# A change to a kernel

A Trainium2 kernel in raw Bass. Each change is traced through the code before it is run; then its result is given, and at the end why.

## The inputs

The reference program's inputs, by name, type and shape:

~~~text
L0_attn_hidden_states: float32 [1, 1024, 512]
L0_attn_Wq: float32 [4096, 512]
L0_attn_bq: float32 [4096]
L0_attn_Wk: float32 [1024, 512]
L0_attn_bk: float32 [1024]
L0_attn_Wv: float32 [1024, 512]
L0_attn_bv: float32 [1024]
L0_attn_Wo: float32 [512, 4096]
L0_attn_M: float32 [8, 128, 128]
L0_attn_z: float32 [8, 128]
L0_ffn_ln_w: float32 [512]
L0_ffn_gate_w: float32 [1792, 512]
L0_ffn_up_w: float32 [1792, 512]
L0_ffn_down_w: float32 [512, 1792]
L1_attn_Wqkv: float32 [512, 544]
L1_attn_Wo: float32 [512, 512]
L1_ffn_base_W: float32 [512, 512]
L1_ffn_gate_W: float32 [28, 512]
L1_ffn_lora_A: float32 [28, 8, 512]
L1_ffn_lora_B: float32 [28, 512, 8]
~~~

## The kernel

This version passes the check below. Parts that the changes do not touch are left out, as marked.

~~~python
from contextlib import ExitStack
import numpy as np
import concourse.bass as bass
from concourse import mybir
F32 = mybir.dt.float32
F32R = mybir.dt.float32r
BF16 = mybir.dt.bfloat16
U32 = mybir.dt.uint32
ALU = mybir.AluOpType
ACT = mybir.ActivationFunctionType
X = mybir.AxisListType.X
P = 128
S = 1024
HID = 512
NT = S // P
# ... lines 16 to 20 left out
INNER = 1792
NJ = INNER // P
RMS_EPS = 1e-5
HALF = 4
# ... lines 25 to 33 left out
STK = 64
# ... lines 35 to 123 left out
        for step, after, place in (("turn0", 0, 4), ("norm0", 1, 2), ("turn1", 1, 4), ("norm1", 2, 2), ("turn2", 2, 4),
                                   ("high", 3, 1), ("low", 3, 3), ("project0", 4, 0), ("project1", 4, 1),
                                   ("project2", 4, 2), ("project3", 4, 3), ("stats", 5, 1), ("apply", 6, 0)):
            slots[enter[t] + after][4][place].append((t, step))
        for step, after, place in (("stats3", -1, 1), ("norm3", 0, 0), ("turn3", 0, 4), ("high3", 1, 1), ("low3", 1, 3)):
# ... lines 129 to 131 left out
def build(nc, A, out):
    ctx = ExitStack()
    with ctx:
# ... lines 135 to 160 left out
        shift_t = sb("shift_t", [STK, 2, P], F32R)
# ... lines 162 to 207 left out
        silu = at("silu", c_at, 58, [P, 2, HALF * P])
        hid = at("hid", c_at, 62, [P, 2, HALF * P])
        hid_hi = at("hid_hi", c_at, 66, [P, 2, HALF * P], F32R)
        hid_lo = at("hid_lo", c_at, 70, [P, 2, HALF * P], F32R)
# ... lines 212 to 215 left out
        qs = at("qs", c_at, 106, [P, 2, H1, STK], F32R)
        qt = at("qt", c_at, 0, [P, PAIRS, S], F32R)
        kt = at("kt", c_at, 64, [P, 2, S], F32R)
        ks = at("ks", c_at, 72, [P, 2, 2, STK], F32R)
# ... lines 220 to 232 left out
        psum = ctx.enter_context(nc.psum_tensor("psum", [P, 8, BANK], F32))
        TR = [psum[:, b, :] for b in (6, 7, 6, 4)]
        Q0, SIGT, Y0 = psum[:, 0:2, :], psum[:, 2:4, :], [psum[:, 4, :], psum[:, 5, :]]
        GATE, UP, Y1 = psum[:, 0, :], psum[:, 1, :], psum[:, 2:6, :]
        QP, KVP, STKT = [psum[:, 0, :], psum[:, 1, :]], psum[:, 7, 0:2 * D1], [psum[:, 4, :], psum[:, 5, :]]
# ... lines 238 to 249 left out
        pre_var, pre_rstd, nx_ready, tr_done, nt_hi_ready, nt_ready = (
            sems(n, PHASES) for n in ("pre_var", "pre_rstd", "nx_ready", "tr_done", "nt_hi_ready", "nt_ready"))
        nx_unscaled = sem("nx_unscaled")
        y_done, post_var, post_rstd, delta_ready, x_ready = (
            sems(n, PHASES) for n in ("y_done", "post_var", "post_rstd", "delta_ready", "x_ready"))
# ... lines 255 to 262 left out
        wf_hi_ready, wf_ready, g_done, u_done, silu_ready, hid_f_ready, hid_hi_ready, hid_ready, down_done = map(
            sem, ("wf_hi_ready", "wf_ready", "g_done", "u_done", "silu_ready", "hid_f_ready", "hid_hi_ready",
                  "hid_ready", "down_done"))
# ... lines 266 to 268 left out
        qkv_done, q_hi_ready, k_hi_ready, v_ready, qs_ready, ks_ready, pads_ready, qs_bias = map(
            sem, ("qkv_done", "q_hi_ready", "k_hi_ready", "v_ready", "qs_ready", "ks_ready", "pads_ready", "qs_bias"))
        ktr_done, kt_ready, qtr_done, qt_act, qt_dve = map(sem, ("ktr_done", "kt_ready", "qtr_done", "qt_act", "qt_dve"))
# ... lines 272 to 292 left out
        def cols(t):
            return slice(t * P, (t + 1) * P)
        def tile_transpose(p, t):
            if p in (1, 2):
                return mt_hi[:, :, cols(t)], mt_lo[:, :, cols(t)]
            if p == 3:
                return qt[:, 0:KC, cols(t)], qt[:, KC:2 * KC, cols(t)]
            return nt_hi[:, t % 2], nt_lo[:, t % 2]
        def delta_of(p, t):
            if p == 1 and t % HALF >= 2:
                return nx[:, 1, t % 2, :]
            return (delta3 if p == 3 else delta)[:, t % 2, :]
        def f32(ap):
            return ap.bitcast(F32)
        block = ctx.enter_context(nc.Block())
        @block.sync
        def _(sp):
# ... lines 310 to 329 left out
            for c in range(2 * NJ):
# ... lines 331 to 335 left out
                sp.dma_start(wf_raw[:, c % RAW_BUFS, :], A["wf"][c % NJ]).then_inc(wf_in[c % RAW_BUFS], 16)
                if c == 4:
                    sp.wait_ge(y_done[0], NT)
                    sp.dma_start(wkv_raw[:], A["wkv"]).then_inc(wkv_in, 16)
                    sp.dma_start(qbias[:].rearrange("p t h b -> p t (h b)"), A["c_qbias"]).then_inc(tab_in, 16)
            for t in range(NT):
                sp.wait_ge(shift_t_ready, t + 1)
                for p in range(2):
                    for part in range(2):
                        row = STK * p + BIAS_ROWS - 2 + part
                        src = (2 * p + part) * PAIRS
                        sp.dma_start(f32(qt[row:row + 1, :, cols(t)]), f32(shift_t[src:src + PAIRS, t % 2, :]))\
                          .then_inc(shift_in[t % 2], 16)
                if t == 1:
                    sp.wait_ge(qs_bias, 2 * NT)
                    sp.wait_ge(ktr_done, NT)
# ... lines 352 to 364 left out
            for t in range(NT):
                sp.wait_ge(x_ready[3], t + 1)
                sp.dma_start(out[0, cols(t), :], x[:, t, :]).then_inc(out_sem, 16)
            sp.wait_ge(out_sem, 16 * NT)
        @block.vector
        def _(dve):
# ... lines 371 to 375 left out
            def stats(kind, i, src, ready):
                link(dve.bn_stats(bn[:, kind, i, :], src))
                link(dve.bn_aggr(mv[:, kind, i, :], bn[:, kind, i, :]))
                v = mv[:, kind, i, 1:2]
                if kind == 0 and i // NT == 1:
                    ins = dve.tensor_scalar(ve[:, kind, i:i + 1], v, 1.0 + RMS_EPS, LN_EPS * RMS_EPS, ALU.mult, ALU.add)
                else:
                    ins = dve.tensor_scalar(ve[:, kind, i:i + 1], v, LN_EPS, None, ALU.add)
                ins.then_inc(ready, 1)
            def pre_stats(p, t):
                if p == 0:
                    dve.wait_ge(x_in[t], 16)
                else:
                    dve.wait_ge(x_ready[p - 1], t + 1)
                stats(0, p * NT + t, x[:, t, :], pre_var[p])
            def pre_norm(p, t):
                i = p * NT + t
                dve.wait_ge(pre_rstd[p], t + 1)
                if t >= 2:
                    dve.wait_ge(tr_done[p], t - 1)
                dve.tensor_scalar(nx[:, int(p == 1), t % 2, :], x[:, t, :], mv[:, 0, i, 0:1], rstd[:, 0, i:i + 1],
                                  ALU.subtract, ALU.mult).then_inc(nx_unscaled if p == 1 else nx_ready[p], 1)
            def pre_lo(p, t):
                hi, lo = tile_transpose(p, t)
                dve.wait_ge(nt_hi_ready[p], t + 1)
# ... lines 401 to 407 stand in the diff
                dve.tensor_tensor(wq_lo[:, k, :], wq_raw[:, k, :], f32(wq_hi[:, k, :]), ALU.subtract)\
                   .then_inc(wq_ready, 1)
            def wo_sum(h):
                dve.wait_ge(wo0_in[h % WO_BUFS], 16 * (h // WO_BUFS + 1))
                if h >= 2:
                    dve.wait_ge(wsum_lo_ready, h - 1)
                dve.tensor_reduce(wsum[:, 0], wo0_raw[:, h % WO_BUFS].rearrange("p g n -> p n g"), X, ALU.add)\
                   .then_inc(wsum_ready[0], 1)
            def wo_low(h):
                dve.wait_ge(wsum_hi_ready, h + 1)
                if h >= 2:
                    dve.wait_ge(mw_done, h - 1)
                dve.tensor_tensor(wsum_lo[:, h % 2], wsum[:, h % 2], f32(wsum_hi[:, h % 2]), ALU.subtract)\
                   .then_inc(wsum_lo_ready, 1)
            def mw_low(h):
                dve.wait_ge(mw_hi_ready, h + 1)
                dve.tensor_tensor(mw_lo[:, h, :], Y0[h % 2], f32(mw_hi[:, h, :]), ALU.subtract).then_inc(mw_ready, 1)
            def q_bias(t):
                dve.wait_ge(q0_done, t + 1)
                if t == 0:
                    dve.wait_ge(bz_in, 32)
                if t:
                    dve.wait_ge(q0_exp, t)
                    dve.wait_ge(q0_relu, t)
# ... lines 432 to 442 left out
                dve.reciprocal(den[:, t, 2, :], den[:, t, 1, :]).then_inc(den_ready, 1)
            def sig_low(t):
                dve.wait_ge(sigt_hi_ready, t + 1)
                dve.tensor_tensor(sigt_lo[:], SIGT.rearrange("p a (h n) -> p (a h) n", h=H0 // 2), f32(sigt_hi[:]),
                                  ALU.subtract).then_inc(sigt_ready, 1)
            def hidden(c):
                dve.wait_ge(silu_ready, c + 1)
                dve.wait_ge(u_done, c + 1)
                if c >= 2:
                    dve.wait_ge(hid_ready, c - 1)
                dve.tensor_tensor(hid[:, c % 2, :], silu[:, c % 2, :], UP, ALU.mult).then_inc(hid_f_ready, 1)
            def hidden_low(c):
                dve.wait_ge(hid_hi_ready, c + 1)
                dve.tensor_tensor(hid_lo[:, c % 2, :], hid[:, c % 2, :], f32(hid_hi[:, c % 2, :]), ALU.subtract)\
                   .then_inc(hid_ready, 1)
            pre_stats(0, 0)
            pre_norm(0, 0)
            pre_stats(0, 1)
            wq_low(0)
            pre_lo(0, 0)
            pre_norm(0, 1)
            for k in range(1, KC):
                wq_low(k)
            pre_lo(0, 1)
# ... lines 467 to 480 stand in the diff
                        wo_sum(h)
                for h in range(first, min(first + 2, last)):
                    wo_low(h)
                if first + 2 < last and first % 2 == 0:
                    wo_sum(first + 2)
                if i == 0:
                    dve.wait_ge(mask_in, 16)
                    dve.tensor_copy(masks[:], mask_raw[:]).then_inc(mask_ready, 1)
                if i < NT:
                    q_bias(i)
                if i + 2 < NT:
                    pre_norm(0, i + 2)
                if i < NT:
                    sigma(i)
                for h in range(first, last):
                    mw_low(h)
                    if h + 2 < last:
                        wo_low(h + 2)
                if 2 <= i:
                    post_stats(0, i - 2, Y0[i % 2])
                if 3 <= i:
                    pre_lo(1, i - 3)
                if i + 2 < NT:
                    pre_lo(0, i + 2)
                if i < NT:
                    denominator(i)
            def y1(t):
                return Y1[:, t % HALF, :]
# ... lines 509 to 525 stand in the diff
                if 0 <= turned + 2 < HALF:
# ... lines 527 to 534 stand in the diff
                dve.scalar_tensor_tensor(s[:, :, QLO:QLO + D1], QP[t % 2].rearrange("p (h d) -> p h d", d=D1), SCALE,
                                         f32(s[:, :, QHI:QHI + D1]), ALU.mult, ALU.subtract).then_inc(qs_ready, 1)
            def k_low(t):
                dve.wait_ge(k_hi_ready, t + 1)
                for r in range(2):
                    ins = dve.tensor_tensor(ks[:, t % 2, r, QHI + D1:QLO], KVP[:, 0:D1],
                                            f32(ks[:, t % 2, r, QHI:QHI + D1]), ALU.subtract)
                    ins.then_inc(ks_ready, 1)
            def q_turned(t):
                for g in (1, 3):
                    dve.wait_ge(qtr_done, 4 * t + g + 1)
                    dve.tensor_copy(qt[:, 4 * g:4 * g + 4, cols(t)],
                                    STKT[g % 2].rearrange("p (j n) -> p j n", j=4)).then_inc(qt_dve, 1)
            def row_maxima(t, n):
                b = t % 2
                use = s1_base[t] + n
                if n < len(pieces[t]):
                    q, j, nh, k0, kw, part = pieces[t][n]
                    dve.wait_ge(s1_done, use + 1)
                    if n == 0 and t >= 2:
                        dve.wait_ge(shift_ready, t - 1)
                    dve.tensor_reduce(rowmax[:, b, part, q, j:j + nh],
                                      s1_bank(use)[:, 0:nh * kw].rearrange("p (h k) -> p h k", h=nh), X, ALU.max)\
                       .then_inc(s1_read, 1)
                    if n < len(pieces[t]) - 1:
                        return
                    dve.wait_ge(s1_read, use + 1)
                    m = rowmax[:, b, 0, :]
                    if (t + 1) * P > BANK:
                        link(dve.tensor_tensor(wshift[:, b, 0, :], rowmax[:, b, 0, :], rowmax[:, b, 1, :], ALU.max))
                        m = wshift[:, b, 0, :]
                    link(dve.tensor_tensor(wshift[:, b, 1, :], w0[:, t, :], m, ALU.subtract))
                    w = wshift[:, b, 1, :]
                    link(dve.tensor_copy(shift[:, b, :, 0, :].bitcast(F32R), w))
                    dve.tensor_tensor(shift[:, b, :, 1, :], w, shift[:, b, :, 0, :], ALU.subtract)\
                       .then_inc(shift_ready, 1)
                else:
                    dve.wait_ge(s1_done, use + 1)
                    if t >= 2:
                        dve.wait_ge(shift_in[b], 64 * (t // 2))
                    dve.tensor_copy(shift_t[:, b, :], s1_bank(use)[0:STK, 0:P]).then_inc(s1_read, 1)
# ... lines 576 to 592 stand in the diff
                if step in ("norm0", "norm1"):
                    q = int(step == "norm1")
                    dve.wait_ge(bg_o, 2 * t + q + 1)
                    o = BG.rearrange("p (i g v) -> p i g v", i=4, g=4)
                    r = rsum[:, t % 2, q, :].rearrange("p (i g) -> p i g", i=4)
                    link(dve.reciprocal(r, o[:, :, :, D1]))
                    to = attn.rearrange("p (g i q d) -> p i g q d", g=4, i=4, q=2)[:, :, :, q, :]
                    dve.tensor_tensor(to, o[:, :, :, 0:D1], r.unsqueeze(3).broadcast_to([P, 4, 4, D1]), ALU.mult)\
                       .then_inc(bg_o_read, 1)
                elif step == "low":
                    dve.wait_ge(at_hi_ready, t + 1)
                    dve.tensor_tensor(at_lo, BG.rearrange("p (k n) -> p k n", k=KC), f32(at_hi), ALU.subtract)\
                       .then_inc(bg_a_read, 1)
                elif step == "stats":
                    post_stats(2, t, BG)
                elif step == "stats3":
                    pre_stats(3, t)
                elif step == "norm3":
                    pre_norm(3, t)
                elif step == "low3":
                    pre_lo(3, t)
            def gates(t):
                dve.wait_ge(l3_done, t + 1)
                l = logit[:, t % 2, :]
                link(dve.tensor_copy(l, L3[t % 2][:, 0:NE]))
# ... lines 618 to 661 left out
        def _(act):
            def split_hi(dst, src, sem_, scale=1.0):
                act.activation(dst, src, ACT.Copy, scale=scale).then_inc(sem_, 1)
            def pre_hi(p, t):
                hi, _ = tile_transpose(p, t)
                act.wait_ge(tr_done[p], t + 1)
                if p == 0 and t >= 2:
                    act.wait_ge(q0_done, t - 1)
                split_hi(hi, TR[p].rearrange("p (k n) -> p k n", k=KC), nt_hi_ready[p])
            def post_apply(p, t, y):
                i = p * NT + t
                act.wait_ge(post_rstd[p], t + 1)
                if p == 1:
                    if t >= HALF:
                        act.wait_ge(x_ready[p], t - HALF + 1)
                elif t >= 2:
                    act.wait_ge(x_ready[p], t - 1)
                act.activation(delta_of(p, t), y, ACT.Identity, bias=mv[:, 1, i, 0:1],
                               scale=rstd[:, 1, i:i + 1]).then_inc(delta_ready[p], 1)
            act.wait_ge(wq_in[0], 16)
            split_hi(wq_hi[:, 0, :], wq_raw[:, 0, :], wq_hi_ready)
            pre_hi(0, 0)
# ... lines 684 to 686 left out
            pre_hi(0, 1)
            act.wait_ge(m_in, 16)
            split_hi(m_hi[:], m_raw[:], m_hi_ready)
            def sig_high(t):
                act.wait_ge(sigt_done, t + 1)
                if t:
                    act.wait_ge(y_done[0], t)
                split_hi(sigt_hi[:], SIGT.rearrange("p a (h n) -> p (a h) n", h=H0 // 2), sigt_hi_ready)
            def weight_hi(c):
                act.wait_ge(wf_in[c % RAW_BUFS], 16 * (c // RAW_BUFS + 1))
                if c >= WBUFS:
                    act.wait_ge(down_done, c - WBUFS + 1)
# ... lines 699 to 706 left out
            for i in range(NT + 2):
                if 2 <= i:
                    sig_high(i - 2)
                if 1 <= i <= NT:
                    act.wait_ge(den_ready, i)
                    for h in range(H0):
                        w = slice(h * D0, (h + 1) * D0)
                        s = sig[:, (i - 1) % 2, w]
                        ins = act.activation(s, s, ACT.Copy, scale=den[:, i - 1, 2, h:h + 1])
                    ins.then_inc(sig_scaled, 1)
                first, last = (HEADS_AT[i], HEADS_AT[i + 1]) if i < 3 else (0, 0)
                def wsum_high(h):
                    act.wait_ge(wsum_ready[h % 2], h // 2 + 1)
                    if h >= 2:
                        act.wait_ge(mw_done, h - 1)
                    split_hi(wsum_hi[:, h % 2], wsum[:, h % 2], wsum_hi_ready)
                for h in range(first, min(first + 2, last)):
                    wsum_high(h)
                if i < NT:
                    act.wait_ge(q0_ready, i + 1)
                    if i:
                        act.wait_ge(sig_ready, i)
                    act.activation(e0[:], q0[:], ACT.Exp).then_inc(q0_exp, 1)
                    act.activation(q0[:], q0[:], ACT.Relu).then_inc(q0_relu, 1)
                for h in range(first, last):
                    act.wait_ge(mw_done, h + 1)
                    split_hi(mw_hi[:, h, :], Y0[h % 2], mw_hi_ready)
                    if h + 2 < last:
# ... lines 735 to 741 stand in the diff
                if i + 2 < NT:
                    pre_hi(0, i + 2)
                if 2 <= i:
                    post_apply(0, i - 2, Y0[i % 2])
                if i == NT:
                    weight_hi(1)
# ... lines 748 to 755 stand in the diff
                    pre_hi(2, c - NJ - 4)
                act.wait_ge(hid_f_ready, c + 1)
# ... lines 758 to 763 stand in the diff
                if c == NJ:
                    for t in range(HALF):
                        post_apply(1, t, Y1[:, t, :])
# ... lines 767 to 782 stand in the diff
                    act.activation(vals[:, t, 0:D1], KVP[:, D1:2 * D1], ACT.Copy).then_inc(v_ready, 1)
                    act.activation(kk[:, :, QHI:QHI + D1], KVP[:, 0:D1].unsqueeze(1).broadcast_to([P, 2, D1]), ACT.Copy)\
                       .then_inc(act_step, 1)
# ... lines 786 to 791 stand in the diff
                                       STKT[g % 2].rearrange("p (j n) -> p j n", j=4), ACT.Copy).then_inc(qt_act, 1)
                if t < NT:
                    s = qs[:, t % 2, :, :]
                    if t >= 2:
                        act.wait_ge(qtr_done, 4 * (t - 1))
                    q = QP[t % 2].rearrange("p (h d) -> p h d", d=D1)
# ... lines 798 to 805 stand in the diff
                    if t:
                        act.wait_ge(bg_o, 2 * t)
                    act.activation(o_sb[:], PV, ACT.Copy).then_inc(o_read, 1)
                elif step == "high":
                    act.wait_ge(bg_a, t + 1)
                    if t:
                        act.wait_ge(y_done[2], t)
                    split_hi(at_hi, BG.rearrange("p (k n) -> p k n", k=KC), at_hi_ready)
                elif step == "apply":
                    post_apply(2, t, BG)
                elif step == "high3":
                    pre_hi(3, t)
            def experts(e):
                i = e // 2
                if e % 2 == 0:
                    if i < NT:
                        act.wait_ge(gap_ready, i + 1)
                        act.activation(prob[:, i, 1:2], prob[:, i, 0:1], ACT.Exp).then_inc(gap_exp, 1)
                else:
                    if 1 <= i <= NT:
                        t = i - 1
                        act.wait_ge(ht_done, t + 1)
                        if t >= 2:
                            act.wait_ge(y_done[3], t - 1)
                        split_hi(ht_hi[:, t % 2], HT[0:ER // 2, :].rearrange("p (c n) -> p c n", c=2), ht_hi_ready)
# ... lines 831 to 847 left out
        def _(pool):
# ... lines 849 to 871 left out
            def add(p, t):
                pool.wait_ge(delta_ready[p], t + 1)
# ... lines 874 to 876 left out
            pool.memset(vals[:, :, D1:D1 + 1], 1.0).then_inc(pads_ready, 1)
            pre_scale(0, 0)
            pre_scale(0, 1)
            def weight_lo(c):
                pool.wait_ge(wf_hi_ready, c + 1)
                b, r = c % WBUFS, c % RAW_BUFS
                pool.tensor_tensor(wf_lo[:, b, :], wf_raw[:, r, :], f32(wf_hi[:, b, :]), ALU.subtract)\
                    .then_inc(wf_ready, 1)
            def wo_sum(h):
                b = h % WO_BUFS
                pool.wait_ge(wo0_in[b], 16 * (h // WO_BUFS + 1))
                w = wo0_raw[:, b]
                pool.tensor_tensor(w[:, 0:2], w[:, 0:2], w[:, 2:4], ALU.add).then_inc(wo_half, 1)
                pool.wait_ge(wo_half, h // 2 + 1)
                if h >= 2:
                    pool.wait_ge(wsum_lo_ready, h - 1)
                pool.tensor_tensor(wsum[:, 1], w[:, 0], w[:, 1], ALU.add).then_inc(wsum_ready[1], 1)
            pool.wait_ge(m_hi_ready, 1)
            pool.tensor_tensor(m_lo[:], m_raw[:], f32(m_hi[:]), ALU.subtract).then_inc(m_ready, 1)
            for i in range(NT + 2):
                for h in range(HEADS_AT[min(i, 3)], HEADS_AT[min(i + 1, 3)]):
                    if h % 2:
                        wo_sum(h)
                if 3 <= i:
                    pre_scale(1, i - 3)
                if i + 2 < NT:
                    pre_scale(0, i + 2)
                if 3 <= i:
                    weigh(i - 3)
                if i < NT:
                    pool.wait_ge(sig_ready, i + 1)
# ... lines 908 to 920 stand in the diff
                    weigh(NT - 1)
                if c >= 2:
                    weight_lo(c)
                if c == NJ + 1:
                    for t in range(HALF):
                        post_scale(1, t)
                if 0 <= c - NJ - 2 < HALF:
                    add(1, c - NJ - 2)
                if 9 <= c < 9 + KC:
                    k = c - 9
                    pool.wait_ge(wkv_hi_ready, k + 1)
                    pool.tensor_tensor(wkv_lo[:, k], wkv_raw[:, k], f32(wkv_hi[:, k]), ALU.subtract)\
                        .then_inc(wkv_ready, 1)
                if c == 9 + KC:
                    pool.memset(f32(qs[:, :, :, QLO + D1:STK]), 0.0).then_inc(pads_ready, 1)
                if 0 <= c - NJ - 4 < HALF:
                    pre_scale(2, c - NJ - 4)
# ... lines 938 to 943 stand in the diff
                add(1, t)
            for t in range(NT):
                b = t % 2
                if t >= 2:
                    pool.wait_ge(qtr_done, 4 * (t - 1))
                    pool.wait_ge(ktr_done, t - 1)
                if t == 0:
                    pool.wait_ge(tab_in, 64)
                pool.tensor_copy(qs[:, b, :, 0:BIAS_ROWS], qbias[:, t]).then_inc(qs_bias, 1)
                pool.tensor_copy(ks[:, b, :, 0:BIAS_ROWS],
                                 kbias[:, t, :].unsqueeze(1).broadcast_to([P, 2, BIAS_ROWS])).then_inc(qs_bias, 1)
                if 1 <= t <= HALF:
                    pre_scale(2, t + HALF - 1)
            pool.wait_ge(wo1_in, 16)
            pool.wait_ge(qkv_done, NT)
            pool.tensor_copy(wo1_hi[:], wo1_raw[:]).then_inc(wo1_hi_ready, 1)
            pool.wait_ge(wo1_hi_ready, 1)
            pool.tensor_tensor(wo1_lo[:], wo1_raw[:], f32(wo1_hi[:]), ALU.subtract).then_inc(wo1_ready, 1)
            def expert_weights(k):
                pool.wait_ge(we_in[k % 2], 16 * (k // 2 + 1))
                pool.tensor_copy(we_hi[:, k, :], we_raw[:, k % 2, :]).then_inc(we_hi_ready, 1)
                pool.wait_ge(we_hi_ready, k + 1)
                pool.tensor_tensor(we_lo[:, k, :], we_raw[:, k % 2, :], f32(we_hi[:, k, :]), ALU.subtract)\
                    .then_inc(we_ready, 1)
# ... lines 968 to 989 left out
        def _(pe):
# ... lines 991 to 994 left out
            def turn(dst, src):
                return pe.transpose(dst, src, ident[:])
            def pre_turn(p, t):
                pe.wait_ge(nx_ready[p], t + 1)
                if t:
                    pe.wait_ge(nt_ready[p], t)
                for k in range(KC):
                    ins = turn(TR[p][:, k * P:(k + 1) * P], nx[:, int(p == 1), t % 2, k * P:(k + 1) * P])
                ins.then_inc(tr_done[p], 1)
            def gate_up(c, part):
                b = c % WBUFS
                tok = slice(c // NJ * HALF * P, (c // NJ + 1) * HALF * P)
                pe.wait_ge(wf_ready, c + 1)
                if c % NJ == 0:
                    pe.wait_ge(nt_ready[1], HALF * (c // NJ + 1))
                dst, start, free, done = ((GATE, GW, silu_ready, g_done), (UP, UW, hid_f_ready, u_done))[part]
                if c:
                    pe.wait_ge(free, c)
                else:
                    pe.wait_ge(q0_ready, NT)
                for k in range(KC):
                    w = slice(start + k * P, start + (k + 1) * P)
                    pe.matmul(dst, wf_hi[:, b, w], mt_hi[:, k, tok], start=(k == 0), stop=False)
                    pe.matmul(dst, wf_hi[:, b, w], mt_lo[:, k, tok], start=False, stop=False)
                    ins = pe.matmul(dst, wf_lo[:, b, w], mt_hi[:, k, tok], start=False, stop=(k == KC - 1))
                ins.then_inc(done, 1)
            pe.wait_ge(id_in, 16)
            pre_turn(0, 0)
            pre_turn(0, 1)
            for i in range(NT + 2):
                if i < NT:
                    pe.wait_ge(nt_ready[0], i + 1)
                    if i:
                        pe.wait_ge(q0_ready, i)
                    for n in range(2):
                        for k in range(KC):
                            if i == 0 and n == 0:
                                pe.wait_ge(wq_ready, k + 1)
                            w = slice(n * HID, (n + 1) * HID)
                            ins = product(Q0[:, n, :], nt_hi[:, i % 2, k], nt_lo[:, i % 2, k],
                                          wq_hi[:, k, w], wq_lo[:, k, w], k == 0, k == KC - 1)
                    ins.then_inc(q0_done, 1)
                if i < 3:
                    if i == 0:
                        pe.wait_ge(m_ready, 1)
                    for h in range(HEADS_AT[i], HEADS_AT[i + 1]):
                        pe.wait_ge(wsum_lo_ready, h + 1)
                        if h >= 2:
# ... lines 1043 to 1053 stand in the diff
                    if t == 0:
                        pe.wait_ge(mw_ready, H0)
                    if t >= 2:
                        pe.wait_ge(delta_ready[0], t - 1)
                    for h in range(H0):
                        ins = product(Y0[t % 2], sigt_hi[:, h], sigt_lo[:, h], mw_hi[:, h], mw_lo[:, h],
                                      h == 0, h == H0 - 1)
                    ins.then_inc(y_done[0], 1)
                if 3 <= i:
                    pre_turn(1, i - 3)
                if i + 2 < NT:
                    pre_turn(0, i + 2)
                if 1 <= i <= NT:
                    t = i - 1
                    pe.wait_ge(sig_scaled, t + 1)
                    if t:
                        pe.wait_ge(sigt_ready, t)
# ... lines 1071 to 1078 stand in the diff
                w = slice(DW, DW + HID)
                for m in range(HALF):
                    if c == NJ:
# ... lines 1082 to 1102 stand in the diff
                dst = s1_bank(use)
                if use >= s1_base[2] + S1_BUFS:
                    pe.wait_ge(s1_read, use - S1_BUFS + 1)
                elif use >= s1_base[2]:
                    pe.wait_ge(s1_read, s1_base[2])
                elif use >= 2:
                    pe.wait_ge(s1_read, use - 1)
                if n == len(pieces[t]):
                    pe.wait_ge(shift_ready, t + 1)
                    pe.transpose(dst[0:STK, 0:P], shift[:, t % 2].rearrange("p q s j -> p (q s j)"), ident[:])\
                      .then_inc(s1_done, 1)
                    return
                q, j, nh, k0, kw, part = pieces[t][n]
                diagonal = k0 + kw == (t + 1) * P
                for i in range(nh):
                    ins = pe.matmul(dst[:, i * kw:(i + 1) * kw], qt[:, j + i, cols(t)], kt[:, q, k0:k0 + kw],
                                    start=(i == 0), stop=not diagonal, skip_group_check=True)
                if diagonal:
                    ins = pe.matmul(dst[:, 0:nh * kw].rearrange("p (h k) -> p h k", h=nh)[:, :, kw - P:kw],
                                    masks[:, 0, :], masks[:, 1, :].unsqueeze(1).broadcast_to([P, nh, P]),
                                    start=False, stop=True, skip_group_check=True)
                ins.then_inc(s1_done, 1)
# ... lines 1125 to 1138 stand in the diff
                        pe.wait_ge(qs_ready, t - 1)
                    if t:
                        pe.wait_ge(v_ready, t)
                    for dst, w in ((QP[t % 2], slice(0, HID)), (KVP, slice(HID, HID + 2 * D1))):
                        for k in range(KC):
                            ins = product(dst, mt_hi[:, k, cols(t)], mt_lo[:, k, cols(t)], wkv_hi[:, k, w], wkv_lo[:, k, w],
# ... lines 1145 to 1154 stand in the diff
                            pe.wait_ge(qt_act, 2 * u + 1)
                        if g == 3:
                            pe.wait_ge(qt_dve, 2 * u + 1)
                        for j in range(4):
                            pair = 4 * g + j
# ... lines 1160 to 1167 stand in the diff
                    last = early[t][-1][0]
                    pe.wait_ge(qt_act, 2 * (last + 1))
                    pe.wait_ge(qt_dve, 2 * (last + 1))
                for item in early[t]:
                    s1_item(*item)
            def s2_piece(use, t, kb, p, g):
                dst = s2_bank(use)
                if use < last_use + 2:
                    if use >= S2_BUFS:
                        pe.wait_ge(p_ready, use - S2_BUFS + 1)
                elif use < last_use + 4:
                    pe.wait_ge(s1_read, s1_base[NT - 1] + len(pieces[NT - 1]) + 1)
                else:
                    pe.wait_ge(p_ready, use - 4 + 1)
                diagonal = kb == t
                ins = pe.matmul(dst, kt[:, p, cols(kb)], qt[:, 4 * g:4 * g + 4, cols(t)],
                                start=True, stop=not diagonal, skip_group_check=True)
                if diagonal:
                    ins = pe.matmul(dst, masks[:, 0, :], masks[:, 2, :].unsqueeze(1).broadcast_to([P, 4, P]),
                                    start=False, stop=True, skip_group_check=True)
                ins.then_inc(s2_done, 1)
            def values(batch, t, kb, p):
                pe.wait_ge(p_ready, 4 * batch + 4)
                if kb == 0 and p == 0 and t:
                    pe.wait_ge(o_read, t)
# ... lines 1193 to 1197 left out
            def back(t, step):
                if step in ("turn0", "turn1"):
                    q = int(step == "turn1")
                    if q == 0:
                        pe.wait_ge(o_read, t + 1)
                        if t:
                            pe.wait_ge(delta_ready[2], t)
                        if turned3_before[t]:
                            pe.wait_ge(nt_ready[3], turned3_before[t])
                    else:
                        pe.wait_ge(bg_o_read, 2 * t + 1)
                    for i in range(4):
                        ins = turn(BG[:, i * P:(i + 1) * P], o_sb[:, q, i * P:(i + 1) * P])
                    ins.then_inc(bg_o, 1)
                elif step == "turn2":
                    pe.wait_ge(bg_o_read, 2 * t + 2)
                    for k in range(KC):
                        ins = turn(BG[:, k * P:(k + 1) * P], attn[:, k * P:(k + 1) * P])
                    ins.then_inc(bg_a, 1)
                elif step[:-1] == "project":
# ... lines 1218 to 1223 left out
                    if k == KC - 1:
                        ins.then_inc(y_done[2], 1)
                elif step == "turn3":
                    pe.wait_ge(delta_ready[2], projected_before[t])
                    pre_turn(3, t)
            def experts(e):
                i = e // 2
                if e % 2 == 0 and i < NT:
                    pe.wait_ge(nt_ready[3], i + 1)
# ... lines 1233 to 1241 left out
                    if i >= 4:
                        pe.wait_ge(delta_ready[3], i - 3)
                    for k in range(KC):
                        product(O3[i % 4], hi[:, k], lo[:, k], we_hi[:, k, 0:HID], we_lo[:, k, 0:HID], k == 0, False)
                if e % 2 and 2 <= i < NT + 2:
# ... lines 1247 to 1253 left out
                    ins.then_inc(y_done[3], 1)
                if e % 2 and 1 <= i <= NT:
# ... lines 1256 to 1259 left out
                    for c in range(2):
                        ins = turn(HT[0:ER // 2, c * P:(c + 1) * P], hs[:, t % 2, c * (ER // 2):(c + 1) * (ER // 2)])
                    ins.then_inc(ht_done, 1)
            pe.wait_ge(qt_act, 2 * NT)
# ... lines 1264 to 1284 left out
def layouts(i):
# ... lines 1286 to 1288 left out
    gate, up = (i[f"L0_ffn_{n}_w"].reshape(NJ, P, KC, P).transpose(0, 3, 2, 1).reshape(NJ, P, KC * P)
                for n in ("gate", "up"))
    down = i["L0_ffn_down_w"].T.reshape(NJ, P, HID)
# ... lines 1292 to 1319 left out
~~~

## The check

Each version is built for the chip and then run in the instruction-level simulator with its race detector on. The run must end, and the outputs must be finite and agree with the reference within bounds. A version can fail by a data race, a semaphore race, a deadlock, NaN or inf, wrong values, a read of memory that it has not written, or a refusal by the build. The simulator fills memory that was never written with NaN and refuses most reads of bytes that still belong to an earlier tile. The race detector takes semaphore waits and drains, with what follows from them, as order. Queue order serves between TensorE's matmuls and transposes, except in the row-tile case below; on another engine it does not order a compute instruction's write after an earlier compute instruction's read, whatever the distance. It also counts as data races, when nothing orders them, two engines on one PSUM bank and 32-partition quadrant, reads included; two matmuls from different row tiles of one tiling mode into one bank and quadrant; and two Pool instructions in which different Q7 cores both read or both write the same 16 partitions, the cores being counted from each operand's start partition. A wait on an engine's compute instruction covers its earlier compute instructions. Most reads of SBUF or PSUM bytes last written under another tensor's name are refused, padding included.

## Change 1, to the kernel above

~~~diff
--- before.py
+++ after.py
@@ -401,7 +401,7 @@
                 dve.tensor_tensor(lo, TR[p].rearrange("p (k n) -> p k n", k=KC), f32(hi), ALU.subtract)\
                    .then_inc(nt_ready[p], 1)
             def post_stats(p, t, y):
-                dve.wait_ge(y_done[p], t + 1 if p != 1 else t // HALF + 1)
+                dve.wait_ge(y_done[p], t + 1)
                 stats(1, p * NT + t, y, post_var[p])
             def wq_low(k):
                 dve.wait_ge(wq_hi_ready, k + 1)
@@ -467,14 +467,14 @@
             for i in range(NT + 2):
                 if 2 <= i:
                     sig_low(i - 2)
+                if i == NT + 1:
+                    hidden(0)
                 if 3 <= i:
                     pre_stats(1, i - 3)
                 if i + 2 < NT:
                     pre_stats(0, i + 2)
                 if 3 <= i:
                     pre_norm(1, i - 3)
-                if i == NT:
-                    hidden(0)
                 first, last = (HEADS_AT[i], HEADS_AT[i + 1]) if i < 3 else (0, 0)
                 for h in range(first, min(first + 2, last)):
                     if h % 2 == 0:
@@ -509,17 +509,17 @@
             hidden_low(0)
             for c in range(1, 2 * NJ):
                 turned = c - NJ - 4
+                hidden(c)
                 if c == 1:
                     pre_stats(1, NT - 1)
-                    pre_norm(1, NT - 1)
-                hidden(c)
-                if c == 1:
-                    pre_lo(1, NT - 1)
                 if 0 <= turned + 1 < HALF:
                     pre_norm(2, turned + 1)
                 if 0 <= turned < HALF:
                     pre_lo(2, turned)
                 hidden_low(c)
+                if c == 1:
+                    pre_norm(1, NT - 1)
+                    pre_lo(1, NT - 1)
                 if c == NJ:
                     for t in range(HALF):
                         post_stats(1, t, y1(t))
@@ -527,8 +527,6 @@
                     pre_stats(2, turned + 2)
             for t in range(HALF, NT):
                 post_stats(1, t, y1(t))
-            for p in range(2):
-                dve.memset(f32(kt[STK * (1 - p):STK * (2 - p), p, :]), 0.0).then_inc(pads_ready, 1)
             def q_low(t):
                 dve.wait_ge(q_hi_ready, t + 1)
                 s = qs[:, t % 2, :, :]
@@ -576,17 +574,18 @@
                     dve.wait_ge(s1_read, use + 1)
                     dve.sem_inc(shift_t_ready, 1)
             for t in range(NT + 1):
+                if 1 <= t <= HALF:
+                    pre_stats(2, t + HALF - 1)
+                if 2 <= t <= HALF + 1:
+                    pre_lo(2, t + HALF - 2)
                 if t < NT:
                     k_low(t)
                 if t >= 1:
                     q_turned(t - 1)
                 if 1 <= t <= HALF:
-                    pre_stats(2, t + HALF - 1)
+                    pre_norm(2, t + HALF - 1)
                 if t < NT:
                     q_low(t)
-                if 1 <= t <= HALF:
-                    pre_norm(2, t + HALF - 1)
-                    pre_lo(2, t + HALF - 1)
                 for item in early[t]:
                     row_maxima(*item)
             def back(t, step):
@@ -735,7 +734,7 @@
                         wsum_high(h + 2)
                 if i == NT - 1:
                     weight_hi(0)
-                if i == NT:
+                if i == NT + 1:
                     gate_silu(0)
                 if 3 <= i:
                     pre_hi(1, i - 3)
@@ -748,8 +747,6 @@
             for c in range(2 * NJ):
                 if c:
                     gate_silu(c)
-                if c == 1:
-                    pre_hi(1, NT - 1)
                 if c + 2 < 2 * NJ:
                     weight_hi(c + 2)
                 if 0 <= c - NJ - 4 < HALF:
@@ -758,6 +755,8 @@
                 if c >= 2:
                     act.wait_ge(down_done, c - 1)
                 split_hi(hid_hi[:, c % 2, :], hid[:, c % 2, :], hid_hi_ready)
+                if c == 1:
+                    pre_hi(1, NT - 1)
                 if 8 <= c < 8 + KC:
                     act.wait_ge(wkv_in, 16)
                     split_hi(wkv_hi[:, c - 8], wkv_raw[:, c - 8], wkv_hi_ready)
@@ -767,16 +766,12 @@
             for t in range(HALF, NT):
                 post_apply(1, t, Y1[:, t - HALF, :])
             for t in range(NT + 1):
-                if t >= 1:
-                    u = t - 1
-                    act.wait_ge(ktr_done, u + 1)
-                    for p in range(2):
-                        r = slice(STK * p, STK * (p + 1))
-                        act.activation(kt[r, p, cols(u)], STKT[0][r, 0:P], ACT.Copy).then_inc(kt_ready, 1)
+                if 2 <= t <= HALF + 1:
+                    pre_hi(2, t + HALF - 2)
                 if t < NT:
                     act.wait_ge(qkv_done, t + 1)
                     if t == 0:
-                        act.wait_ge(pads_ready, 5)
+                        act.wait_ge(pads_ready, 4)
                     if t >= 2:
                         act.wait_ge(ktr_done, t - 1)
                     kk = ks[:, t % 2, :, :]
@@ -786,6 +781,11 @@
                     act.activation(kk[:, :, QLO:QLO + D1], KVP[:, 0:D1].unsqueeze(1).broadcast_to([P, 2, D1]), ACT.Copy)\
                        .then_inc(k_hi_ready, 1)
                 if t >= 1:
+                    u = t - 1
+                    act.wait_ge(ktr_done, u + 1)
+                    for p in range(2):
+                        r = slice(STK * p, STK * (p + 1))
+                        act.activation(kt[r, p, cols(u)], TR[2][r, 0:P], ACT.Copy).then_inc(kt_ready, 1)
                     for g in (0, 2):
                         act.wait_ge(qtr_done, 4 * u + g + 1)
                         act.activation(qt[:, 4 * g:4 * g + 4, cols(u)],
@@ -798,8 +798,6 @@
                     act.activation(s[:, :, QHI:QHI + 2 * D1].rearrange("p h (r d) -> p h r d", r=2),
                                    q.unsqueeze(2).broadcast_to([P, H1, 2, D1]), ACT.Copy, scale=SCALE)\
                        .then_inc(q_hi_ready, 1)
-                if 1 <= t <= HALF:
-                    pre_hi(2, t + HALF - 1)
             def back(t, step):
                 if step == "copy":
                     act.wait_ge(pv_done, batch_base[t] + 2 * (t + 1))
@@ -908,13 +906,11 @@
                     if i:
                         pool.wait_ge(den_ready, i)
                     pool.tensor_tensor(prod[:], sig[:, i % 2, :], z_b[:], ALU.mult).then_inc(prod_ready, 1)
-                if i == NT - 1:
-                    weight_lo(0)
                 if 2 <= i:
                     post_scale(0, i - 2)
                     add(0, i - 2)
-                if i == NT:
-                    weight_lo(1)
+                if NT - 1 <= i <= NT:
+                    weight_lo(i - NT + 1)
             for c in range(2 * NJ):
                 if c == 1:
                     pre_scale(1, NT - 1)
@@ -938,6 +934,7 @@
             pool.wait_ge(hid_ready, 2 * NJ)
             pool.wait_ge(down_done, 2 * NJ)
             pool.memset(f32(ks[:, :, :, QLO + D1:STK]), 0.0).then_inc(pads_ready, 1)
+            pool.memset(f32(kt[:]), 0.0).then_inc(pads_ready, 1)
             for t in range(HALF, NT):
                 post_scale(1, t)
             for t in range(HALF, NT):
@@ -1043,11 +1040,6 @@
                             pe.wait_ge(mw_ready, h - 1)
                         product(Y0[h % 2], m_hi[:, h], m_lo[:, h], wsum_hi[:, h % 2], wsum_lo[:, h % 2], True, True)\
                             .then_inc(mw_done, 1)
-                if i == NT:
-                    gate_up(0, 0)
-                    gate_up(0, 1)
-                if i == NT + 1:
-                    gate_up(1, 0)
                 if 2 <= i:
                     t = i - 2
                     pe.wait_ge(sigt_ready, t + 1)
@@ -1071,8 +1063,9 @@
                     for h in range(H0):
                         ins = turn(SIGT[:, h // 4, (h % 4) * P:(h % 4 + 1) * P], sig[:, t % 2, h * D0:(h + 1) * D0])
                     ins.then_inc(sigt_done, 1)
-                if i == NT + 1:
-                    gate_up(1, 1)
+                if NT <= i:
+                    gate_up(i - NT, 0)
+                    gate_up(i - NT, 1)
             def down(c):
                 b, j = c % WBUFS, c % NJ
                 pe.wait_ge(hid_ready, c + 1)
@@ -1082,21 +1075,25 @@
                         pe.wait_ge(delta_ready[1], m + 1)
                     ins = product(Y1[:, m, :], hid_hi[:, c % 2, m * P:(m + 1) * P], hid_lo[:, c % 2, m * P:(m + 1) * P],
                                   wf_hi[:, b, w], wf_lo[:, b, w], j == 0, j == NJ - 1)
-                ins.then_inc(down_done, 1)
-                if j == NJ - 1:
-                    pe.wait_ge(down_done, c + 1)
-                    pe.sem_inc(y_done[1], 1)
+                    if j == NJ - 1:
+                        ins.then_inc(y_done[1], 1)
+                if j < NJ - 1:
+                    ins.then_inc(down_done, 1)
+                else:
+                    pe.wait_ge(y_done[1], HALF * (c // NJ + 1))
+                    pe.sem_inc(down_done, 1)
             for c in range(2 * NJ):
                 if c >= 2:
                     gate_up(c, 0)
                     gate_up(c, 1)
+                if 0 <= c - NJ - 4 < HALF:
+                    pre_turn(2, c - NJ - 4)
                 if c == 1:
                     pe.wait_ge(delta_ready[0], NT)
-                    pre_turn(1, NT - 1)
-                if 0 <= c - NJ - 4 < HALF:
-                    pre_turn(2, c - NJ - 4)
                 if c:
                     down(c - 1)
+                if c == 1:
+                    pre_turn(1, NT - 1)
             down(2 * NJ - 1)
             def s1_item(t, n):
                 use = s1_base[t] + n
@@ -1125,14 +1122,10 @@
             pe.wait_ge(wkv_ready, KC)
             for t in range(NT + 1):
                 u = t - 1
-                if u >= 0:
-                    if u == 0:
-                        pe.wait_ge(delta_ready[1], NT)
-                    else:
-                        pe.wait_ge(qt_act, 2 * u)
-                    pe.wait_ge(qs_bias, 2 * t)
-                    pe.wait_ge(ks_ready, 2 * t)
-                    turn(STKT[0][:, 0:P], f32(ks[:, u % 2].rearrange("p r c -> p (r c)"))).then_inc(ktr_done, 1)
+                if 2 <= t <= HALF + 1:
+                    if u:
+                        pe.wait_ge(kt_ready, 2 * u)
+                    pre_turn(2, t + HALF - 2)
                 if t < NT:
                     pe.wait_ge(nt_ready[2], t + 1)
                     if t >= 2:
@@ -1145,10 +1138,18 @@
                                           k == 0, k == KC - 1)
                     ins.then_inc(qkv_done, 1)
                 if u >= 0:
+                    pe.wait_ge(nt_ready[2], min(NT, max(HALF, u + HALF)))
+                    if u:
+                        pe.wait_ge(kt_ready, 2 * u)
+                    pe.wait_ge(qs_bias, 2 * t)
+                    pe.wait_ge(ks_ready, 2 * t)
+                    turn(TR[2][:, 0:P], f32(ks[:, u % 2].rearrange("p r c -> p (r c)"))).then_inc(ktr_done, 1)
                     pe.wait_ge(qs_ready, t)
                     for g in range(4):
-                        if g == 0:
-                            pe.wait_ge(kt_ready, 2 * (u + 1))
+                        if g == 0 and u == 0:
+                            pe.wait_ge(delta_ready[1], NT)
+                        if g == 0 and u:
+                            pe.wait_ge(qt_act, 2 * u)
                         if g == 1 and u:
                             pe.wait_ge(qt_dve, 2 * u)
                         if g == 2:
@@ -1160,8 +1161,6 @@
                             ins = turn(STKT[g % 2][:, j * P:(j + 1) * P],
                                        f32(qs[:, u % 2, 2 * pair:2 * pair + 2, :].rearrange("p q c -> p (q c)")))
                         ins.then_inc(qtr_done, 1)
-                if 1 <= t <= HALF:
-                    pre_turn(2, t + HALF - 1)
                 if early[t]:
                     pe.wait_ge(mask_ready, 1)
                     pe.wait_ge(delta_ready[1], NT)
~~~

### Trace

1. The hunks in the diff's order.
   - `post_stats`: the wait becomes `y_done[p] >= t+1` for p=1 too.
   - DVE: `hidden(0)` moves from i=NT to i=NT+1. For c=1, `hidden(1)` comes first and `pre_norm/pre_lo(1,7)` come last.
   - DVE: the two `kt` pad memsets go.
   - DVE QKV loop: `pre_stats`, `pre_lo` and `pre_norm` are shifted. `pre_lo(2, t+HALF-2)` now runs for t=2..5.
   - ACT: `gate_silu(0)` moves to NT+1 and `pre_hi(1,7)` moves after the c=1 split. The `kt` copies come later and read `TR[2]` (bank 6) instead of `STKT[0]` (bank 4). The `pads_ready` wait goes from 5 to 4, and `pre_hi(2,..)` is shifted.
   - Pool: `weight_lo(0/1)` come after `add`, and there is a new full `kt` memset.
   - PE: `gate_up(0)` and `gate_up(1)` are placed at the ends of i=8 and i=9. `down` increments `y_done[1]` per bank on its last j. `pre_turn(1,7)` comes after `down(0)`.
   - PE QKV loop: `pre_turn(2,..)` moves to the front, and the `ks` transpose moves from before the QKV products to after them, its waits with it.

2. `down` and `post_stats`. For j=13 each m does `ins.then_inc(y_done[1], 1)`, so the values run 1..4 in the first half and 5..8 in the second. PE then waits for `y_done[1]` at 4 or 8 and adds one to `down_done`, giving 14 or 28. `post_stats(1,0)` waits for 1 and reads bank 2 while PE may write bank 3. These are different banks. At c=NJ the bank reuse waits `delta_ready[1] >= m+1`. The counts agree.

3. Does the reordered FFN start deadlock? `gate_up(0)` at PE i=8 needs `wf_ready` 1 (Pool i=7), `nt_ready[1]` 4 (DVE i=6) and `q0_ready` 8. At i=9 DVE `hidden(0)` needs `u_done` 1 and `silu_ready` 1, and ACT produces the latter early in its i=9 from `g_done` 1. PE i=9 then uses `sigt_ready` 8, from `sig_low(7)`, which precedes `hidden(0)`. `gate_up(1,1)` needs `hid_f_ready` 1. No cycle appears.

4. At c=1, ACT reaches `split_hi` after `hid_f_ready` 2. DVE gives that through `hidden(1)`, whose `gate_up(1)` is already issued. `hidden_low(1)`, `pre_norm(1,7)`, Pool's weighing, PE `pre_turn(1,7)` after `down(0)`, ACT `pre_hi(1,7)` and `pre_lo(1,7)` follow in that chain. `down(0)` needs `hid_ready` 1 and, by the wait just ahead of it, `delta_ready[0]` 8. The chain closes. The bodies of `gate_silu`, `pre_scale` and `weigh` and the values of WBUFS and RAW_BUFS are left out; the printed lines show no cycle.

5. Pads. `kt` is 8 KiB at offset 64, over parts of `hid` (62 to 66), `hid_hi` (66 to 70) and `hid_lo` (70 to 74). Pool has waited `hid_ready` 28 and `down_done` 28 before the memset, which covers the DVE, ACT and PE accesses to them. `pads_ready` increments are `vals`, `qs`, `ks` and `kt`, 4 in all, and ACT waits for 4. The full memset covers both zero halves before the ACT copies. This closes.

6. Bank 6 in the QKV loop is shared by `pre_turn(2,..)` and the `ks` transpose. At t=2, `pre_turn(2,4)` follows `kt_ready >= 2`, so ACT's copies for u=0 are done. The `ks` transpose for u=1 waits `nt_ready[2] >= 5`, so ACT and DVE have finished with tile 4. At t=5, u=4, the minimum gives 8, for tile 7. At t=8, u=7, it gives 8 again with `kt_ready` 14. Bank 6 is properly handed over.

7. Progress of the shifted tiles: DVE t=1 makes `pre_norm(2,4)`, used by PE at t=2. DVE t=4 makes `pre_norm(2,7)` after `pre_lo(2,6)`, which depends on PE's t=4 front and ACT's t=4 front, and PE uses it at t=5. `tr_done[2]` 6 for `pre_norm(2,7)` comes from PE t=3. No cycle. The qkv product for t=7 has `nt_ready[2]` 8 from DVE t=5.

8. The moved `ks` block carried waits with it. The old code ran, before the products of iteration t, `pe.wait_ge(ks_ready, 2 * t)`. The products write `KVP`, which is `psum[:, 7, 0:2 * D1]`, one bank for every tile. What else protects that reuse? The readers of tile t-1 in bank 7 are, on ACT, `vals` with `v_ready`, then the `QHI` copy from `KVP[:, 0:D1]` with `act_step`, then the `QLO` copy with `k_hi_ready`. On DVE, `k_low` reads `KVP[:, 0:D1]` twice and increments `ks_ready`, two per tile.

9. By hand at t=1 in the new code: PE skips `pre_turn` (2 <= t is false), waits `nt_ready[2] >= 2` (met in the FFN loop, tiles 0 to 3), skips `if t >= 2`, waits `v_ready >= 1`, and issues the products into `QP[1]` and `KVP`. `v_ready` 1 covers only ACT's first read, the `vals` copy. The two later ACT copies and DVE's `k_low(0)` are not behind it. `ks_ready >= 2` is now waited after those products.

10. Could another wait reach `ks_ready` indirectly? At t=1 neither `nt_ready[2] >= 2` nor `v_ready >= 1` depends on `k_low(0)`, which itself waits for `k_hi_ready` 1, later than `v_ready` 1 on ACT. The QP products come first, but time is not an order. At t=2, `kt_ready >= 2` covers tile 0's transpose and ACT up to its t=1 copies, and those follow tile 1's ACT reads; `nt_ready[2] >= 3` was met in the FFN loop. DVE's `k_low(1)` is still uncovered. At t=7 `nt_ready[2] >= 8` covers DVE only up to `pre_lo(2,7)` in its t=5, before `k_low(5)`; `qs_ready >= 6` reaches past `k_low(5)` but not `k_low(6)`. So the gap recurs.

11. The Trainium skill's PSUM page states that a TensorE write together with a VectorE or ScalarE read in one bank and quadrant is a collision, and that PSUM should be guarded by bank with semaphores. Bank 7 at t=1 has neither the write-after-read order nor bank separation.

12. Remaining: `STKT[0]` (bank 4) at u=0 now waits `delta_ready[1] >= 8` at g=0, and afterwards `qt_act >= 2u`. `STKT[1]` waits `qt_dve`. Both hold, and `shift_t` and the score pieces are unchanged.

13. Forecast: the missing order on `KVP` exists on every schedule, because no chain of waits joins `k_low(t-1)` to the next products. Wrong values are only a possible consequence, met later than the race report. No deadlock was found ahead of it. The expected first failure is a data race on PSUM bank 7 between PE's products of tile 1 and the ACT and DVE reads of tile 0's keys.

Verdict before the run: it fails with a data race (chance of passing: 4 in 100).

### Result

The version failed with a data race.

~~~text
PsumBankConflict: PSUM bank conflict (core 0): PE WRITE(psum) and the earlier Activation READ(psum) both use PSUM bank 7, partitions 0-31, and nothing orders them: the earlier instruction is Activation instruction #236 and engine PE is only synchronized with Activation instructions through #234.
Prior Instruction I-2765 : ACT Activation out=[dt.float32r@ks_90_set+38:[[256, 128], [64, 2], [1, 16]]] in=[dt.float32@psum_set+3584:[[4096, 128], [0, 2], [1, 16]], 0, 1, 0] func=ActivationFunctionType.Copy  update:S[k_hi_ready]++1
Current Instruction I-5975 :  PE Matmult out=[dt.float32@psum_set+3584:[[4096, 128], [1, 32]]] in=[dt.float32r@wkv_hi_84_set+512:[[2176, 128], [1, 32]], dt.float32r@mt_hi_49_set+128:[[4096, 128], [1, 128]]] start_tensor_calc=True stop_tensor_calc=False tile_size=(128, 128) tile_position=(0, 0) 
~~~

## Trying a fix

Steps 8 to 10 found this. The PE write of psum_set+3584 (bank 7) is the KVP product; Activation #236, updating k_hi_ready, is the QLO copy from KVP. PE is synchronized only through #234, two instructions earlier, the vals copy counted by v_ready.

~~~diff
--- before.py
+++ after.py
@@ -1133,4 +1133,5 @@
                     if t:
                         pe.wait_ge(v_ready, t)
+                        pe.wait_ge(ks_ready, 2 * t)
                     for dst, w in ((QP[t % 2], slice(0, HID)), (KVP, slice(HID, HID + 2 * D1))):
                         for k in range(KC):
~~~

ks_ready rises by two per tile, so 2 * t covers k_low(t - 1), and through k_hi_ready the three ACT reads of KVP. DVE issues k_low(t - 1) one iteration earlier, with no need of the products of t, so no cycle appears. The later wait stays, because t = NT has no products but still turns the last ks. The remaining risk is a second fault in the bank 6 handover, the FFN reordering or left-out code. Chance of passing: 87 in 100.

The patched version passed the check.

The pass confirms the cure for the simulator; the patched version was not run on a chip. "Steps 8 to 10 found this" takes in too much: step 10's recurring gap is false. Only t=1 needed the added wait; from t=2 it repeats order that `qt_dve` and `qt_act` already gave. The products of t=1 give up running beside tile 0's key reads. Placing the wait just before the `KVP` products would leave those into `QP` free.

## Why change 1 failed

The check requires an order from waits or drains between a PE write and ACT or DVE reads of one bank and quadrant, and the Trainium skill on PSUM asks for a semaphore there. Before the change, `pe.wait_ge(ks_ready, 2 * t)` stood ahead of the products. A chip can meet the fault too: an overlap raises `PSUM_COLLISION` with wrong reads, and an earlier write replaces the keys. The products into `QP` come first, so how often it would strike is not known.

The trace in hindsight. The forecast was right, by the real cause. Steps 8 and 9 decided it.

Step 10 is false in "DVE's `k_low(1)` is still uncovered" and "So the gap recurs". Its clause that `qs_ready >= 6` does not reach `k_low(6)` is true, but another wait does. At PE iteration t-1 >= 1, with u = t-2, group 3 waits `qt_dve` >= 2u+1 (u = 0 gives 1 at iteration 1, u = 5 gives 11 at iteration 6). `q_turned(u)` gives that after `k_low(t-1)` on DVE. Group 2's `qt_act` >= 2u+1 covers ACT likewise. Only t=1, whose previous iteration has no u >= 0, is open.

Step 13's "no chain of waits joins `k_low(t-1)` to the next products" holds only at t=1.

Step 4 rested partly on left-out bodies. The patched version's pass bears out, for the simulator, the finding of steps 3, 4 and 7 that there is no deadlock.

To carry over. When a block moves behind a PSUM write, check each wait that moves with it against every reader of the bank being rewritten, above all on the first reuse, where waits of an earlier iteration do not yet help.
